# A change to a kernel

A Trainium2 kernel in Tile for eight cores. Each change is traced through the code before it is run; then its result is given, and at the end why.

## The kernel

This version passes the check below.

~~~python
import numpy as np
from concourse import mybir
import concourse.bass as bass
F32 = mybir.dt.float32
BF = mybir.dt.bfloat16
U32 = mybir.dt.uint32
U16 = mybir.dt.uint16
AF = mybir.ActivationFunctionType
OP = mybir.AluOpType
AX = mybir.AxisListType
def input_shard_spec():
    return {"x": (("core_a", "core_b", "hbm"), None, None, None)}
def _consts():
    p = np.arange(128)
    eye = np.eye(128, dtype=np.float32)
    off = {}
    cols = []
    n = 0
    def put(name, a):
        nonlocal n
        off[name] = (n, n + a.shape[1])
        cols.append(a.astype(np.float32))
        n += a.shape[1]
    put("I", eye)
    put("IH", 0.5 * eye)
    put("IQ", 0.25 * eye)
    put("ONE", np.ones((128, 128)))
    i2 = (p[:, None] % 64 == np.arange(64)[None]).astype(np.float32)
    put("NEG", -64.0 * i2)
    put("I2", i2)
    put("BO", -0.5 * (p[:, None] // 64 == p[None] // 64))
    put("MK", (p[:, None] % 8 == np.arange(8)[None]).astype(np.float32))
    sel = np.zeros((128, 8, 128), np.float32)
    for q in range(128):
        sel[q, (q % 64) // 8, (q // 64) * 64:(q // 64) * 64 + 64] = 1
    put("SEL", sel.reshape(128, 1024))
    r = np.zeros((128, 2, 128), np.float32)
    r[np.arange(48), 0, np.arange(48)] = 1
    r[np.arange(48), 1, 64 + np.arange(48)] = 1
    put("R", r.reshape(128, 256))
    cb = np.concatenate(cols, 1)
    import ml_dtypes
    cb = cb.astype(ml_dtypes.bfloat16)
    cmb = ((p[:, None] % 64 == p[None] % 64) & (p[:, None] % 64 < 48)) / 16.0
    cf = np.concatenate([eye, (p % 64)[:, None], cmb], 1).astype(np.float32)
    return cb, off, cf
def kernel(tc, ins, outs):
    nc = tc.nc
    out = outs[0][:, :, :, :]
    pe, act, dve, pool, sp = nc.tensor, nc.scalar, nc.vector, nc.gpsimd, nc.sync
    cbn, off, cfn = _consts()
    cbd = nc.inline_tensor(cbn, "kcb")
    cfd = nc.inline_tensor(cfn, "kcf")
    ins = {k: v[tuple(slice(None) for _ in v.shape)] for k, v in ins.items()}
    x = ins["x"]
    with tc.tile_pool(name="c", bufs=1) as cp, tc.tile_pool(name="w", bufs=2) as wp, \
            tc.tile_pool(name="z", bufs=2, space=bass.MemoryType.PSUM) as zp, \
            tc.tile_pool(name="ps", bufs=6, space=bass.MemoryType.PSUM) as pp:
        def ps(name):
            return pp.tile([128, 512], F32, name=name, tag="w")
        x2 = cp.tile([96, 2, 32, 32], BF, name="x2")
        xs = x.rearrange("b c h w -> c b (h w)")
        for d in range(2):
            (sp if d == 0 else act).dma_start(out=x2[48 * d:48 * d + 48].rearrange("c b h w -> c b (h w)"), in_=xs)
        cb = cp.tile([128, cbn.shape[1]], BF, name="cb")
        prm = cp.tile([128, 24], BF, name="prm")
        dve.memset(prm[:], 0.0)
        fw = cp.tile([48, 48], BF, name="fw")
        sp.dma_start(out=fw[:], in_=ins["L0_conv_fc1_w"])
        col = {}
        def pcol(name, key, rows, eng, n):
            i = len(col)
            col[name] = i
            for r0 in rows:
                eng.dma_start(out=prm[r0:r0 + n, i:i + 1], in_=ins[key].unsqueeze(1))
        pcol("fs", "L0_conv_fc1_s", (0,), act, 48)
        pcol("fb", "L0_conv_fc1_b", (0,), act, 48)
        pcol("ft", "L0_conv_fc1_t", (0,), act, 48)
        sp.dma_start(out=cb[:], in_=cbd[:])
        cf = cp.tile([128, cfn.shape[1]], F32, name="cf")
        sp.dma_start(out=cf[:], in_=cfd[:])
        ewt = cp.tile([96, 96], BF, name="ewt")
        act.dma_start(out=ewt[:], in_=ins["L0_conv_ew"])
        pcol("es", "L0_conv_es", (0,), act, 96)
        pcol("eb", "L0_conv_eb", (0,), act, 96)
        pcol("et", "L0_conv_et", (0,), act, 96)
        f2w = cp.tile([48, 96], BF, name="f2w")
        sp.dma_start(out=f2w[:], in_=ins["L0_conv_fc2_w"])
        wraw = cp.tile([128, 4 * 864], BF, name="wraw")
        for d, k in enumerate(("L1_conv_w_f", "L1_conv_w_b")):
            src = ins[k].rearrange("(g o) i a b -> o g (i a b)", g=4)
            dst = wraw[:].rearrange("p (g f) -> p g f", g=4)
            pool.dma_start(out=dst[64 * d:64 * d + 48], in_=src)
        pcol("s2", "L0_conv_fc2_s", (0, 64), pool, 48)
        pcol("b2", "L0_conv_fc2_b", (0, 64), pool, 48)
        pcol("t2", "L0_conv_fc2_t", (0, 64), pool, 48)
        pcol("ga", "L1_conv_gamma", (0, 64), pool, 48)
        pcol("be", "L1_conv_beta", (0, 64), pool, 48)
        wpj = cp.tile([48, 128], BF, name="wpj")
        dve.memset(wpj[:], 0.0)
        sp.dma_start(out=wpj[:].rearrange("o (d c) -> o d c", d=2)[:, :, 0:48],
                     in_=ins["L1_conv_w_proj"].rearrange("o (d c) -> o d c", d=2))
        def C(name, rows=slice(None), shape=None):
            a, b = off[name]
            return cb[rows, a:b]
        def P(name, n=128):
            return prm[0:n, col[name]:col[name] + 1]
        I = C("I")
        IF = cf[:, 0:128]
        jcol = cf[:, 128:129]
        CMB = cf[:, 129:257]
        x1 = cp.tile([128, 32, 2, 34], BF, name="x1")
        hs = cp.tile([128, 32, 2, 34], BF, name="hs")
        WX = cp.tile([128, 3, 4, 128], BF, name="WX")
        WH = cp.tile([128, 3, 4, 128], BF, name="WH")
        BT = cp.tile([128, 2, 8, 128], BF, name="BT")
        WcT = cp.tile([96, 3, 128], BF, name="WcT")
        F = cp.tile([96, 2, 128], BF, name="F")
        PJ = cp.tile([128, 2, 128], BF, name="PJ")
        xn = cp.tile([128, 2, 8, 48], F32, name="xn")
        pool.memset(WcT[:], 0.0)
        pool.memset(BT[:], 0.0)
        pool.memset(F[:], 0.0)
        pool.memset(WX[:], 0.0)
        pool.memset(WH[:], 0.0)
        pool.memset(x1[:], 0.0)
        pool.memset(x1[32:64], 0.5)
        pool.memset(hs[:], 0.0)
        pool.memset(PJ[:], 0.0)
        weffb = cp.tile([48, 49], F32, name="weffb")
        dve.tensor_scalar(weffb[:, 0:48], fw[:], P("fs", 48), None, OP.mult)
        dve.tensor_scalar(weffb[:, 48:49], P("fb", 48), P("fs", 48), P("ft", 48), OP.mult, OP.add)
        whm = cp.tile([48, 96], BF, name="whm")
        dve.tensor_copy(whm[:, 0:48], weffb[:, 0:48])
        dve.tensor_tensor(whm[:, 48:96], weffb[:, 0:48], whm[:, 0:48], OP.subtract)
        db = cp.tile([48, 48], F32, name="db")
        dgb = cp.tile([48, 2, 48], BF, name="dgb")
        dve.tensor_scalar(db[:], IF[0:48, 0:48], weffb[:, 48:49], None, OP.mult)
        dve.tensor_copy(dgb[:, 0], db[:])
        dve.tensor_tensor(dgb[:, 1], db[:], dgb[:, 0], OP.subtract)
        pw = ps("pw")
        pe.matmul(pw[0:96, 0:48], lhsT=whm[:], rhs=I[0:48, 0:48], start=True, stop=True)
        W1T = cp.tile([96, 48], BF, name="W1T")
        act.copy(W1T[:], pw[0:96, 0:48])
        x2v = x2[:].rearrange("c b (wr r) (wc k) -> c b wr r wc k", wr=4, wc=4)
        WR = [(0, 3), (1, 2)]
        xw = cp.tile([96, 2, 8, 2, 64], BF, name="xw")
        for hf in range(2):
            for w in range(2):
                for b in range(2):
                    o_ = xw[:, hf, 4 * b:4 * b + 4, w, :].rearrange("p q (r k) -> p r q k", r=8)
                    i_ = x2v[:, b, WR[hf][w]]
                    if hf == 1:
                        pool.tensor_copy(o_, i_)
                    elif w == 0:
                        dve.tensor_copy(o_, i_)
                    else:
                        act.copy(o_, i_)
        def pair_ap(hf, p):
            return xw[:, hf, p].rearrange("p w n -> p (w n)")
        ss = cp.tile([128, 16], F32, name="ss")
        nods = []
        for hf in range(2):
            nd = ps("nd")
            ndv = nd[:, 0:384].rearrange("p (q c) -> p q c", q=8)
            for j in range(2):
                pe.matmul(ndv, lhsT=C("ONE")[0:48], rhs=dgb[:, j].unsqueeze(1).to_broadcast([48, 8, 48]),
                          start=(j == 0), stop=False, skip_group_check=True)
            for p in range(8):
                pe.matmul(ndv[:, p], lhsT=pair_ap(hf, p), rhs=W1T[:], start=False, stop=True, skip_group_check=True)
            sq = wp.tile([128, 384], F32, name="sq")
            act.activation(sq[:], nd[:, 0:384], AF.Square)
            dve.tensor_reduce(ss[:, hf * 8:hf * 8 + 8], sq[:].rearrange("p (q c) -> p q c", q=8), AX.X, OP.add)
            nods.append(ndv)
        mx = cp.tile([128, 16], F32, name="mx")
        rn = cp.tile([128, 16], F32, name="rn")
        sqv = cp.tile([128, 16], F32, name="sqv")
        dve.tensor_scalar(mx[:], ss[:], 1e-24, None, OP.max)
        act.activation(mx[:], mx[:], AF.Sqrt)
        dve.reciprocal(rn[:], mx[:])
        dve.tensor_scalar(sqv[:], ss[:], 1e24, 1.0, OP.mult, OP.min)
        Gs = []
        for hf in range(2):
            dve.tensor_tensor(xn[:, hf], nods[hf], rn[:, hf * 8:hf * 8 + 8].unsqueeze(2).to_broadcast([128, 8, 48]), OP.mult)
            Dq = wp.tile([128, 8, 64], BF, name="Dq")
            pool.tensor_tensor(Dq[:], C("I2").unsqueeze(1).to_broadcast([128, 8, 64]),
                               sqv[:, hf * 8:hf * 8 + 8].unsqueeze(2).to_broadcast([128, 8, 64]), OP.mult)
            pt = ps("pt")
            ptv = pt[:].rearrange("p (q n) -> p q n", q=8)
            for p in range(8):
                for w in range(2):
                    r = slice(64 * w, 64 * w + 64)
                    pe.matmul(ptv[64 * w:64 * w + 48, p], lhsT=xn[r, hf, p, :], rhs=IF[r, r], start=True, stop=True)
            xnT = wp.tile([128, 8, 64], F32, name="xnT")
            for w in range(2):
                r = slice(64 * w, 64 * w + 48)
                (act.copy if w == 0 else dve.tensor_copy)(xnT[r], ptv[r])
            G = ps("G")
            Gv = G[:].rearrange("p (q m) -> p q m", q=8)
            pe.matmul(Gv, lhsT=I, rhs=C("NEG").unsqueeze(1).to_broadcast([128, 8, 64]), start=True, stop=False, skip_group_check=True)
            pe.matmul(Gv, lhsT=C("BO"), rhs=Dq[:], start=False, stop=False, skip_group_check=True)
            for p in range(8):
                for w in range(2):
                    a = xnT[64 * w:64 * w + 48, p]
                    pe.matmul(Gv[64 * w:64 * w + 64, p], lhsT=a, rhs=a, start=False, stop=True, skip_group_check=True)
            Gs.append(Gv)
        esb = cp.tile([96, 1], F32, name="esb")
        dve.tensor_scalar(esb[:], P("eb", 96), P("es", 96), P("et", 96), OP.mult, OP.add)
        pe1 = ps("pe1")
        for j in range(2):
            pe.matmul(pe1[0:48, j * 96:j * 96 + 96], lhsT=ewt[:, 48 * j:48 * j + 48], rhs=I[0:96, 0:96], start=True, stop=True)
        eT = cp.tile([48, 3, 96], F32, name="eT")
        act.copy(eT[:, 2], pe1[0:48, 0:96])
        act.copy(eT[:, 1], pe1[0:48, 96:192])
        dve.tensor_tensor(eT[:, 0], eT[:, 2], eT[:, 1], OP.subtract)
        pe2 = ps("pe2")
        for j in range(3):
            pe.matmul(pe2[0:96, 49 * j:49 * j + 49], lhsT=eT[:, j], rhs=weffb[:], start=True, stop=True)
        wc = cp.tile([96, 3, 49], F32, name="wc")
        dve.tensor_scalar(wc[:].rearrange("p a b -> p (a b)"), pe2[0:96, 0:147], P("es", 96), None, OP.mult)
        whl = cp.tile([96, 3, 96], BF, name="whl")
        dve.tensor_copy(whl[:, :, 0:48], wc[:, :, 0:48])
        dve.tensor_tensor(whl[:, :, 48:96], wc[:, :, 0:48], whl[:, :, 0:48], OP.subtract)
        bA = cp.tile([96, 1], F32, name="bA")
        dve.tensor_tensor(bA[:], wc[:, 2, 48:49], esb[:], OP.add)
        pe3 = ps("pe3")
        for j in range(3):
            pe.matmul(pe3[0:96, 96 * j:96 * j + 96], lhsT=whl[:, j], rhs=I[0:96, 0:96], start=True, stop=True)
        act.copy(WcT[:, :, 0:96], pe3[0:96, 0:288].rearrange("p (a b) -> p a b", a=3))
        f2s = cp.tile([48, 96], BF, name="f2s")
        dve.tensor_scalar(f2s[:], f2w[:], P("s2", 48), None, OP.mult)
        be2 = cp.tile([112, 1], F32, name="be2")
        dve.tensor_scalar(be2[:], P("b2", 112), P("s2", 112), P("t2", 112), OP.mult, OP.add)
        pf = ps("pf")
        pe.matmul(pf[0:96, 0:48], lhsT=f2s[:], rhs=I[0:48, 0:48], start=True, stop=True)
        act.copy(F[:, 0, 0:48], pf[0:96, 0:48])
        act.copy(F[:, 1, 64:112], pf[0:96, 0:48])
        pj = ps("pj")
        pe.matmul(pj[:, 0:48], lhsT=wpj[:], rhs=C("IH")[0:48, 0:48], start=True, stop=True)
        act.copy(PJ[0:48, 0, 0:48], pj[0:48, 0:48])
        act.copy(PJ[64:112, 0, 64:112], pj[64:112, 0:48])
        act.copy(PJ[0:48, 1, 64:112], pj[0:48, 0:48])
        act.copy(PJ[64:112, 1, 0:48], pj[64:112, 0:48])
        def l0_half(hf):
            Gv = Gs[hf]
            v8 = wp.tile([128, 8, 8], F32, name="v8")
            i8 = wp.tile([128, 8, 8], U32, name="i8")
            for p in range(8):
                dve.max(v8[:, p], Gv[:, p])
            for p in range(8):
                dve.max_index(i8[:, p], v8[:, p], Gv[:, p])
            ib = wp.tile([128, 64], BF, name="ib")
            dve.tensor_copy(ib[:], i8[:].rearrange("p a b -> p (a b)"))
            pi = ps("pi")
            for w in range(2):
                r = slice(64 * w, 64 * w + 64)
                pe.matmul(pi[r, 0:64], lhsT=ib[r, :], rhs=I[r, r], start=True, stop=True)
            D = wp.tile([128, 8, 64], BF, name="D")
            dve.tensor_tensor(D[:], pi[:, 0:64].unsqueeze(1).to_broadcast([128, 8, 64]),
                              C("MK").unsqueeze(2).to_broadcast([128, 8, 64]), OP.mult)
            for q in range(2):
                pb = ps("pbt")
                for p in range(4):
                    pe.matmul(pb[:, p * 96:p * 96 + 96], lhsT=pair_ap(hf, 4 * q + p), rhs=WcT[:, 1, 0:96], start=True, stop=True)
                act.copy(BT[:, hf, 4 * q:4 * q + 4, 0:96], pb[:, 0:384].rearrange("p (a b) -> p a b", a=4))
            gs = wp.tile([96, 2, 512], BF, name="gs")
            for w in range(2):
                pself = ps("pself")
                for b in range(2):
                    pe.matmul(pself[:, 256 * b:256 * b + 256], lhsT=WcT[:, 2], rhs=x2v[:, b, WR[hf][w]].rearrange("c r w k -> c (r w k)"), start=True, stop=True)
                act.activation(gs[:, w], pself[0:96, :], AF.Gelu, bias=bA[:])
            hm = wp.tile([96, 2, 2, 8, 32], BF, name="hm")
            for p in range(8):
                b, wc_ = divmod(p, 4)
                pb = ps("pbc")
                pe.matmul(pb[:], lhsT=C("SEL")[:, 128 * p:128 * p + 128], rhs=D[:].rearrange("p a b -> p (a b)"), start=True, stop=True)
                OH = wp.tile([128, 512], BF, name="OH")
                dve.tensor_scalar(OH[:], pb[:], jcol, None, OP.is_equal)
                gl = wp.tile([96, 2, 512], BF, name="gl")
                for w in range(2):
                    r = slice(64 * w, 64 * w + 64)
                    pg = ps("pg")
                    pe.matmul(pg[:].rearrange("p (k n) -> p k n", k=8), lhsT=WcT[:, 0],
                              rhs=xw[:, hf, p, w].unsqueeze(1).to_broadcast([96, 8, 64]),
                              start=True, stop=False, skip_group_check=True)
                    pe.matmul(pg[:], lhsT=BT[r, hf, p], rhs=OH[r, :], start=False, stop=True, skip_group_check=True)
                    act.activation(gl[:, w], pg[0:96, :], AF.Gelu, bias=bA[:])
                t1 = wp.tile([96, 2, 256], BF, name="t1")
                dve.tensor_tensor(t1[:], gl[:, :, 0:256], gl[:, :, 256:512], OP.max)
                t2 = wp.tile([96, 2, 128], BF, name="t2")
                dve.tensor_tensor(t2[:], t1[:, :, 0:128], t1[:, :, 128:256], OP.max)
                for w in range(2):
                    dve.tensor_tensor(hm[:, w, b, :, 8 * wc_:8 * wc_ + 8],
                                      t2[:, w, 0:64].rearrange("p (r c) -> p r c", r=8),
                                      t2[:, w, 64:128].rearrange("p (r c) -> p r c", r=8), OP.max)
            hmf = hm[:].rearrange("p w b r k -> p w (b r k)")
            dve.tensor_tensor(hmf, hmf, gs[:], OP.max)
            for sw in range(2):
                po = ps("po")
                for k in range(2):
                    w = k ^ sw
                    pe.matmul(po[:], lhsT=F[:, k], rhs=hmf[:, w], start=(k == 0), stop=False, skip_group_check=True)
                for k in range(2):
                    w = k ^ sw
                    for b in range(2):
                        pe.matmul(po[:, 256 * b:256 * b + 256], lhsT=C("R")[0:48, 128 * k:128 * k + 128],
                                  rhs=x2v[0:48, b, WR[hf][w]].rearrange("c r w k -> c (r w k)"), start=False, stop=(k == 1), skip_group_check=True)
                for k in range(2):
                    wr = WR[hf][k ^ sw]
                    rows = slice(64 * k, 64 * k + 48)
                    src = po[rows, :].rearrange("p (b r w) -> p r b w", b=2, r=8)
                    if k == 0:
                        dst = x1[rows, 8 * wr:8 * wr + 8, :, 1:33]
                    else:
                        s0 = 31 - 8 * wr
                        dst = x1[rows, s0 - 7:s0 + 1, :, 1:33][:, ::-1]
                    for b in range(2):
                        if k == 0:
                            act.activation(dst[:, :, b], src[:, :, b], AF.Identity, bias=be2[rows])
                        else:
                            dve.tensor_scalar(dst[:, :, b], src[:, :, b], be2[rows], None, OP.add)
        l0_half(0)
        for d, k in enumerate(("L1_conv_b_f", "L1_conv_b_b")):
            bsrc = ins[k].rearrange("(u g o) -> u g o", u=1, g=4)
            sp.dma_start(out=WX[48:49, 1, :, 64 * d:64 * d + 48], in_=bsrc)
            sp.dma_start(out=WX[49:50, 1, 2, 64 * d:64 * d + 48], in_=bsrc[:, 2])
        GORD = [0, 1, 2, 3]
        for xh, Wd in ((0, WX), (1, WH)):
            for kw in range(3):
                pl = ps("pl")
                for g in range(4):
                    o0 = g * 864 + xh * 432
                    sc = ("IH" if g != 2 else "I") if xh == 0 else ("IQ" if g != 2 else "IH")
                    for d in range(2):
                        r = slice(64 * d, 64 * d + 48)
                        src = wraw[r, o0:o0 + 432].rearrange("p (i k) -> p i k", k=9)[:, :, 3 + kw]
                        pe.matmul(pl[r, g * 48:g * 48 + 48], lhsT=src, rhs=C(sc)[r, 64 * d:64 * d + 48], start=True, stop=True)
                plv = pl[:, 0:192].rearrange("p (g o) -> p g o", g=4)
                act.copy(Wd[0:48, kw, :, 0:48], plv[0:48])
                dve.tensor_copy(Wd[64:112, kw, :, 64:112], plv[64:112])
        l0_half(1)
        ysb = cp.tile([128, 2, 16, 32], BF, name="ysb")
        pool.memset(ysb[96:128], 0.0)
        st6 = cp.tile([112, 4, 6], F32, name="st6")
        T = wp.tile([112, 4, 64], F32, name="T")
        dve.memset(T[:], 0.0)
        z = None
        yp = None
        for t in range(32):
            if t % 2 == 0:
                z = zp.tile([128, 2, 4, 64], F32, name="z")
                for g in range(4):
                    for kw in (1, 0, 2):
                        pe.matmul(z[:, :, g].rearrange("p s (b w) -> p s b w", b=2), lhsT=WX[0:112, kw, g], rhs=x1[0:112, t:t + 2, :, kw:kw + 32],
                                  start=(kw == 1 and g == 0), stop=False, skip_group_check=True)
            zt = z[:, t % 2]
            if t > 0:
                for g in range(4):
                    for kw in range(3):
                        pe.matmul(zt[:, g].rearrange("p (b w) -> p b w", b=2), lhsT=WH[0:112, kw, g], rhs=hs[0:112, t - 1, :, kw:kw + 32],
                                  start=False, stop=(kw == 2), skip_group_check=True)
            og = wp.tile([112, 64], F32, name="og")
            act.activation(T[:, 0:3], zt[0:112, 0:3], AF.Tanh)
            act.activation(og[:], zt[0:112, 3], AF.Tanh)
            uv = wp.tile([112, 2, 64], F32, name="uv")
            dve.scalar_tensor_tensor(uv[:], T[:, 0:2], 1.0, T[:, 2:4], OP.add, OP.mult)
            Tn = wp.tile([112, 4, 64], F32, name="T")
            dve.scalar_tensor_tensor(Tn[:, 3], uv[:, 1], 0.5, uv[:, 0], OP.mult, OP.add)
            th = wp.tile([112, 64], F32, name="th")
            act.activation(th[:], Tn[:, 3], AF.Tanh, scale=0.5)
            dve.scalar_tensor_tensor(hs[0:112, t, :, 1:33], og[:].rearrange("p (b w) -> p b w", b=2), 1.0,
                                     th[:].rearrange("p (b w) -> p b w", b=2), OP.add, OP.mult)
            T = Tn
            if t >= 16:
                s = t - 16
                if s % 4 == 0:
                    yp = ps("yp")
                yv = yp[:, 64 * (s % 4):64 * (s % 4) + 64].rearrange("p (b w) -> p b w", b=2)
                pe.matmul(yv, lhsT=PJ[0:112, 0], rhs=hs[0:112, t, :, 1:33], start=True, stop=False, skip_group_check=True)
                pe.matmul(yv, lhsT=PJ[0:112, 1], rhs=hs[0:112, 31 - t, :, 1:33], start=False, stop=True, skip_group_check=True)
                if s % 4 == 3:
                    dve.bn_stats(st6[:, s // 4], yp[0:112, 0:256])
                    act.copy(ysb[0:112, :, s - 3:s + 1, :].rearrange("p b s w -> p s b w"),
                             yp[0:112, 0:256].rearrange("p (s b w) -> p s b w", s=4, b=2))
        mv = cp.tile([112, 2], F32, name="mv")
        dve.bn_aggr(mv[:], st6[:])
        msq = cp.tile([112, 1], F32, name="msq")
        dve.tensor_tensor(msq[:], mv[:, 0:1], mv[:, 0:1], OP.mult)
        snd = cp.tile([128, 2], F32, name="snd")
        dve.memset(snd[:], 0.0)
        dve.tensor_copy(snd[0:112, 0:1], mv[:, 0:1])
        dve.tensor_tensor(snd[0:112, 1:2], mv[:, 1:2], msq[:], OP.add)
        xg = cp.tile([128, 2, 16, 32], BF, name="xg")
        dve.memset(xg[:], 0.0)
        for b in range(2):
            pool.tensor_copy(xg[0:112, b], x1[0:112, 16:32, b, 1:33])
        ally = cp.tile([128, 8, 1024], BF, name="ally")
        allx = cp.tile([128, 8, 1024], BF, name="allx")
        alls = cp.tile([128, 8, 2], F32, name="alls")
        with tc.collective(replica_groups=[list(range(8))], shared_outs=[ally[:], allx[:], alls[:]], sems=3) as cc:
            inc0 = cc.remote_dma_broadcast_einops(allx[:], xg[:].rearrange("p b s w -> p (b s w)"), remote_sem=cc.sems[0], repeat="R p f -> S p R f")
            inc1 = cc.remote_dma_broadcast_einops(ally[:], ysb[:].rearrange("p b s w -> p (b s w)"), remote_sem=cc.sems[1], repeat="R p f -> S p R f")
            inc2 = cc.remote_dma_broadcast_einops(alls[:], snd[:], remote_sem=cc.sems[2], repeat="R p f -> S p R f")
            cc.wait_inc(cc.sems[0], 16, acquire=[allx[:]])
            cc.wait_inc(cc.sems[1], 16, acquire=[ally[:]])
            cc.wait_inc(cc.sems[2], 16, acquire=[alls[:]])
        ssum = cp.tile([128, 2], F32, name="ssum")
        dve.tensor_reduce(ssum[:], alls[:].rearrange("p r f -> p f r"), AX.X, OP.add)
        pst = ps("pst")
        pe.matmul(pst[:, 0:2], lhsT=CMB, rhs=ssum[:], start=True, stop=True)
        gst = cp.tile([128, 2], F32, name="gst")
        dve.tensor_copy(gst[:], pst[:, 0:2])
        va = cp.tile([128, 4], F32, name="va")
        dve.tensor_tensor(va[:, 0:1], gst[:, 0:1], gst[:, 0:1], OP.mult)
        dve.tensor_tensor(va[:, 1:2], gst[:, 1:2], va[:, 0:1], OP.subtract)
        dve.tensor_scalar(va[:, 1:2], va[:, 1:2], 1e-5, None, OP.add)
        mh = cp.tile([128, 1], F32, name="mh")
        dve.memset(mh[:], -0.5)
        pool.tensor_tensor(va[:, 2:3], va[:, 1:2], mh[:], OP.pow)
        sb = cp.tile([128, 2], F32, name="sb")
        dve.tensor_tensor(sb[:, 0:1], va[:, 2:3], P("ga"), OP.mult)
        dve.tensor_tensor(va[:, 3:4], sb[:, 0:1], gst[:, 0:1], OP.mult)
        dve.tensor_tensor(sb[:, 1:2], P("be"), va[:, 3:4], OP.subtract)
        ov = out.rearrange("(r b) c h w -> c r b (h w)", r=8)
        for r in range(8):
            yr = wp.tile([112, 1024], BF, name="yr")
            act.activation(yr[:], ally[0:112, r], AF.Relu, scale=sb[0:112, 0:1], bias=sb[0:112, 1:2])
            fr = wp.tile([112, 2, 16, 32], BF, name="fr")
            dve.tensor_tensor(fr[0:48].rearrange("p b s w -> p (b s w)"), yr[0:48], allx[0:48, r], OP.add)
            for b in range(2):
                a0 = yr[64:112, 512 * b:512 * b + 512].rearrange("p (s w) -> p s w", s=16)
                a1 = allx[64:112, r, 512 * b:512 * b + 512].rearrange("p (s w) -> p s w", s=16)
                dve.tensor_tensor(fr[64:112, b][:, ::-1], a0, a1, OP.add)
            sp.dma_start(out=ov[:, r, :, 512:1024], in_=fr[0:48].rearrange("p b s w -> p b (s w)"))
            act.dma_start(out=ov[:, r, :, 0:512], in_=fr[64:112].rearrange("p b s w -> p b (s w)"))
~~~

## The check

Each version is built for the chip and then run in the instruction-level simulator with its race detector on. The run must end, and the outputs must be finite and agree with the reference within bounds. A version can fail by a data race, a semaphore race, a deadlock, NaN or inf, wrong values, a read of memory that it has not written, or a refusal by the build. The simulator fills memory that was never written with NaN and refuses most reads of bytes that still belong to an earlier tile. Tile gives a tile its slot at its first write; tiles of one tag take their slots in the order in which the code first writes them, while other ready work may be reordered; a deadlock over slots is found when the kernel is built.

## Change 1, to the kernel above

~~~diff
--- before.py
+++ after.py
@@ -33,6 +33,7 @@
     sel = np.zeros((128, 8, 128), np.float32)
     for q in range(128):
         sel[q, (q % 64) // 8, (q // 64) * 64:(q // 64) * 64 + 64] = 1
+    nA = n
     put("SEL", sel.reshape(128, 1024))
     r = np.zeros((128, 2, 128), np.float32)
     r[np.arange(48), 0, np.arange(48)] = 1
@@ -43,68 +44,71 @@
     cb = cb.astype(ml_dtypes.bfloat16)
     cmb = ((p[:, None] % 64 == p[None] % 64) & (p[:, None] % 64 < 48)) / 16.0
     cf = np.concatenate([eye, (p % 64)[:, None], cmb], 1).astype(np.float32)
-    return cb, off, cf
+    return cb, off, cf, nA
 def kernel(tc, ins, outs):
     nc = tc.nc
     out = outs[0][:, :, :, :]
     pe, act, dve, pool, sp = nc.tensor, nc.scalar, nc.vector, nc.gpsimd, nc.sync
-    cbn, off, cfn = _consts()
+    cbn, off, cfn, nA = _consts()
     cbd = nc.inline_tensor(cbn, "kcb")
     cfd = nc.inline_tensor(cfn, "kcf")
     ins = {k: v[tuple(slice(None) for _ in v.shape)] for k, v in ins.items()}
     x = ins["x"]
     with tc.tile_pool(name="c", bufs=1) as cp, tc.tile_pool(name="w", bufs=2) as wp, \
             tc.tile_pool(name="z", bufs=2, space=bass.MemoryType.PSUM) as zp, \
-            tc.tile_pool(name="ps", bufs=6, space=bass.MemoryType.PSUM) as pp:
+            tc.tile_pool(name="pw", bufs=1, space=bass.MemoryType.PSUM) as pw_pool, \
+            tc.tile_pool(name="ps", bufs=3, space=bass.MemoryType.PSUM) as pp:
         def ps(name):
             return pp.tile([128, 512], F32, name=name, tag="w")
+        act.preload_act_table_set("sqrt_and_others")
         x2 = cp.tile([96, 2, 32, 32], BF, name="x2")
         xs = x.rearrange("b c h w -> c b (h w)")
-        for d in range(2):
-            (sp if d == 0 else act).dma_start(out=x2[48 * d:48 * d + 48].rearrange("c b h w -> c b (h w)"), in_=xs)
+        sp.dma_start(out=x2[0:48].rearrange("c b h w -> c b (h w)"), in_=xs)
+        act.dma_start(out=x2[48:96].rearrange("c b h w -> c b (h w)"), in_=xs)
         cb = cp.tile([128, cbn.shape[1]], BF, name="cb")
-        prm = cp.tile([128, 24], BF, name="prm")
-        dve.memset(prm[:], 0.0)
         fw = cp.tile([48, 48], BF, name="fw")
+        cf = cp.tile([128, cfn.shape[1]], F32, name="cf")
+        prm = {}
+        def pcol(name, key, rows, eng, n):
+            t_ = cp.tile([128, 1], BF, name="prm_" + name)
+            prm[name] = t_
+            if len(rows) == 2:
+                dve.memset(t_[:], 0.0)
+            for r0 in rows:
+                eng.dma_start(out=t_[r0:r0 + n], in_=ins[key].unsqueeze(1))
         sp.dma_start(out=fw[:], in_=ins["L0_conv_fc1_w"])
-        col = {}
-        def pcol(name, key, rows, eng, n):
-            i = len(col)
-            col[name] = i
-            for r0 in rows:
-                eng.dma_start(out=prm[r0:r0 + n, i:i + 1], in_=ins[key].unsqueeze(1))
         pcol("fs", "L0_conv_fc1_s", (0,), act, 48)
-        pcol("fb", "L0_conv_fc1_b", (0,), act, 48)
-        pcol("ft", "L0_conv_fc1_t", (0,), act, 48)
-        sp.dma_start(out=cb[:], in_=cbd[:])
-        cf = cp.tile([128, cfn.shape[1]], F32, name="cf")
+        pcol("fb", "L0_conv_fc1_b", (0,), sp, 48)
+        pcol("ft", "L0_conv_fc1_t", (0,), sp, 48)
+        sp.dma_start(out=cb[:, 0:nA], in_=cbd[:, 0:nA])
         sp.dma_start(out=cf[:], in_=cfd[:])
         ewt = cp.tile([96, 96], BF, name="ewt")
-        act.dma_start(out=ewt[:], in_=ins["L0_conv_ew"])
-        pcol("es", "L0_conv_es", (0,), act, 96)
-        pcol("eb", "L0_conv_eb", (0,), act, 96)
-        pcol("et", "L0_conv_et", (0,), act, 96)
+        pool.dma_start(out=ewt[:], in_=ins["L0_conv_ew"])
+        pcol("es", "L0_conv_es", (0,), pool, 96)
+        pcol("eb", "L0_conv_eb", (0,), pool, 96)
+        pcol("et", "L0_conv_et", (0,), pool, 96)
+        sp.dma_start(out=cb[:, nA:], in_=cbd[:, nA:])
         f2w = cp.tile([48, 96], BF, name="f2w")
         sp.dma_start(out=f2w[:], in_=ins["L0_conv_fc2_w"])
         wraw = cp.tile([128, 4 * 864], BF, name="wraw")
         for d, k in enumerate(("L1_conv_w_f", "L1_conv_w_b")):
             src = ins[k].rearrange("(g o) i a b -> o g (i a b)", g=4)
             dst = wraw[:].rearrange("p (g f) -> p g f", g=4)
-            pool.dma_start(out=dst[64 * d:64 * d + 48], in_=src)
-        pcol("s2", "L0_conv_fc2_s", (0, 64), pool, 48)
-        pcol("b2", "L0_conv_fc2_b", (0, 64), pool, 48)
-        pcol("t2", "L0_conv_fc2_t", (0, 64), pool, 48)
-        pcol("ga", "L1_conv_gamma", (0, 64), pool, 48)
-        pcol("be", "L1_conv_beta", (0, 64), pool, 48)
+            sp.dma_start(out=dst[64 * d:64 * d + 48], in_=src)
+        pcol("s2", "L0_conv_fc2_s", (0, 64), sp, 48)
+        pcol("b2", "L0_conv_fc2_b", (0, 64), sp, 48)
+        pcol("t2", "L0_conv_fc2_t", (0, 64), sp, 48)
         wpj = cp.tile([48, 128], BF, name="wpj")
         dve.memset(wpj[:], 0.0)
         sp.dma_start(out=wpj[:].rearrange("o (d c) -> o d c", d=2)[:, :, 0:48],
                      in_=ins["L1_conv_w_proj"].rearrange("o (d c) -> o d c", d=2))
+        pcol("ga", "L1_conv_gamma", (0, 64), sp, 48)
+        pcol("be", "L1_conv_beta", (0, 64), sp, 48)
         def C(name, rows=slice(None), shape=None):
             a, b = off[name]
             return cb[rows, a:b]
         def P(name, n=128):
-            return prm[0:n, col[name]:col[name] + 1]
+            return prm[name][0:n]
         I = C("I")
         IF = cf[:, 0:128]
         jcol = cf[:, 128:129]
@@ -114,18 +118,21 @@
         WX = cp.tile([128, 3, 4, 128], BF, name="WX")
         WH = cp.tile([128, 3, 4, 128], BF, name="WH")
         BT = cp.tile([128, 2, 8, 128], BF, name="BT")
-        WcT = cp.tile([96, 3, 128], BF, name="WcT")
+        WcT = cp.tile([98, 3, 128], BF, name="WcT")
+        xw = cp.tile([98, 2, 8, 2, 64], BF, name="xw")
         F = cp.tile([96, 2, 128], BF, name="F")
         PJ = cp.tile([128, 2, 128], BF, name="PJ")
         xn = cp.tile([128, 2, 8, 48], F32, name="xn")
         pool.memset(WcT[:], 0.0)
-        pool.memset(BT[:], 0.0)
+        pool.memset(xw[96:98], 1.0)
+        pool.memset(BT[:, :, :, 96:128], 0.0)
         pool.memset(F[:], 0.0)
+        pool.memset(x1[32:64], 0.5)
+        for t_ in (x1, hs):
+            v_ = t_[:].rearrange("p s b w -> p (s b) w")
+            pool.memset(v_[0:128, :, 0:34:33], 0.0)
         pool.memset(WX[:], 0.0)
         pool.memset(WH[:], 0.0)
-        pool.memset(x1[:], 0.0)
-        pool.memset(x1[32:64], 0.5)
-        pool.memset(hs[:], 0.0)
         pool.memset(PJ[:], 0.0)
         weffb = cp.tile([48, 49], F32, name="weffb")
         dve.tensor_scalar(weffb[:, 0:48], fw[:], P("fs", 48), None, OP.mult)
@@ -144,11 +151,10 @@
         act.copy(W1T[:], pw[0:96, 0:48])
         x2v = x2[:].rearrange("c b (wr r) (wc k) -> c b wr r wc k", wr=4, wc=4)
         WR = [(0, 3), (1, 2)]
-        xw = cp.tile([96, 2, 8, 2, 64], BF, name="xw")
         for hf in range(2):
             for w in range(2):
                 for b in range(2):
-                    o_ = xw[:, hf, 4 * b:4 * b + 4, w, :].rearrange("p q (r k) -> p r q k", r=8)
+                    o_ = xw[0:96, hf, 4 * b:4 * b + 4, w, :].rearrange("p q (r k) -> p r q k", r=8)
                     i_ = x2v[:, b, WR[hf][w]]
                     if hf == 1:
                         pool.tensor_copy(o_, i_)
@@ -157,7 +163,7 @@
                     else:
                         act.copy(o_, i_)
         def pair_ap(hf, p):
-            return xw[:, hf, p].rearrange("p w n -> p (w n)")
+            return xw[0:96, hf, p].rearrange("p w n -> p (w n)")
         ss = cp.tile([128, 16], F32, name="ss")
         nods = []
         for hf in range(2):
@@ -218,15 +224,19 @@
             pe.matmul(pe2[0:96, 49 * j:49 * j + 49], lhsT=eT[:, j], rhs=weffb[:], start=True, stop=True)
         wc = cp.tile([96, 3, 49], F32, name="wc")
         dve.tensor_scalar(wc[:].rearrange("p a b -> p (a b)"), pe2[0:96, 0:147], P("es", 96), None, OP.mult)
-        whl = cp.tile([96, 3, 96], BF, name="whl")
+        whl = cp.tile([96, 3, 98], BF, name="whl")
+        dve.memset(whl[:, 1, 96:98], 0.0)
         dve.tensor_copy(whl[:, :, 0:48], wc[:, :, 0:48])
         dve.tensor_tensor(whl[:, :, 48:96], wc[:, :, 0:48], whl[:, :, 0:48], OP.subtract)
         bA = cp.tile([96, 1], F32, name="bA")
         dve.tensor_tensor(bA[:], wc[:, 2, 48:49], esb[:], OP.add)
+        for j in (0, 2):
+            dve.tensor_copy(whl[:, j, 96:97], bA[:])
+            dve.tensor_tensor(whl[:, j, 97:98], bA[:], whl[:, j, 96:97], OP.subtract)
         pe3 = ps("pe3")
         for j in range(3):
-            pe.matmul(pe3[0:96, 96 * j:96 * j + 96], lhsT=whl[:, j], rhs=I[0:96, 0:96], start=True, stop=True)
-        act.copy(WcT[:, :, 0:96], pe3[0:96, 0:288].rearrange("p (a b) -> p a b", a=3))
+            pe.matmul(pe3[0:98, 96 * j:96 * j + 96], lhsT=whl[:, j], rhs=I[0:96, 0:96], start=True, stop=True)
+        act.copy(WcT[:, :, 0:96], pe3[0:98, 0:288].rearrange("p (a b) -> p a b", a=3))
         f2s = cp.tile([48, 96], BF, name="f2s")
         dve.tensor_scalar(f2s[:], f2w[:], P("s2", 48), None, OP.mult)
         be2 = cp.tile([112, 1], F32, name="be2")
@@ -261,14 +271,15 @@
             for q in range(2):
                 pb = ps("pbt")
                 for p in range(4):
-                    pe.matmul(pb[:, p * 96:p * 96 + 96], lhsT=pair_ap(hf, 4 * q + p), rhs=WcT[:, 1, 0:96], start=True, stop=True)
+                    pe.matmul(pb[:, p * 96:p * 96 + 96], lhsT=pair_ap(hf, 4 * q + p), rhs=WcT[0:96, 1, 0:96], start=True, stop=True)
                 act.copy(BT[:, hf, 4 * q:4 * q + 4, 0:96], pb[:, 0:384].rearrange("p (a b) -> p a b", a=4))
             gs = wp.tile([96, 2, 512], BF, name="gs")
             for w in range(2):
                 pself = ps("pself")
                 for b in range(2):
-                    pe.matmul(pself[:, 256 * b:256 * b + 256], lhsT=WcT[:, 2], rhs=x2v[:, b, WR[hf][w]].rearrange("c r w k -> c (r w k)"), start=True, stop=True)
-                act.activation(gs[:, w], pself[0:96, :], AF.Gelu, bias=bA[:])
+                    pe.matmul(pself[:, 256 * b:256 * b + 256].rearrange("p (r q k) -> p r q k", r=8, q=4), lhsT=WcT[:, 2],
+                              rhs=xw[:, hf, 4 * b:4 * b + 4, w].rearrange("p q (r k) -> p r q k", r=8), start=(b == 0), stop=True, skip_group_check=True)
+                act.activation(gs[:, w], pself[0:96, :], AF.Gelu)
             hm = wp.tile([96, 2, 2, 8, 32], BF, name="hm")
             for p in range(8):
                 b, wc_ = divmod(p, 4)
@@ -281,10 +292,10 @@
                     r = slice(64 * w, 64 * w + 64)
                     pg = ps("pg")
                     pe.matmul(pg[:].rearrange("p (k n) -> p k n", k=8), lhsT=WcT[:, 0],
-                              rhs=xw[:, hf, p, w].unsqueeze(1).to_broadcast([96, 8, 64]),
+                              rhs=xw[:, hf, p, w].unsqueeze(1).to_broadcast([98, 8, 64]),
                               start=True, stop=False, skip_group_check=True)
                     pe.matmul(pg[:], lhsT=BT[r, hf, p], rhs=OH[r, :], start=False, stop=True, skip_group_check=True)
-                    act.activation(gl[:, w], pg[0:96, :], AF.Gelu, bias=bA[:])
+                    act.activation(gl[:, w], pg[0:96, :], AF.Gelu)
                 t1 = wp.tile([96, 2, 256], BF, name="t1")
                 dve.tensor_tensor(t1[:], gl[:, :, 0:256], gl[:, :, 256:512], OP.max)
                 t2 = wp.tile([96, 2, 128], BF, name="t2")
@@ -338,39 +349,50 @@
                 plv = pl[:, 0:192].rearrange("p (g o) -> p g o", g=4)
                 act.copy(Wd[0:48, kw, :, 0:48], plv[0:48])
                 dve.tensor_copy(Wd[64:112, kw, :, 64:112], plv[64:112])
-        l0_half(1)
         ysb = cp.tile([128, 2, 16, 32], BF, name="ysb")
         pool.memset(ysb[96:128], 0.0)
         st6 = cp.tile([112, 4, 6], F32, name="st6")
-        T = wp.tile([112, 4, 64], F32, name="T")
-        dve.memset(T[:], 0.0)
-        z = None
+        Cc = wp.tile([112, 64], F32, name="Cc")
+        dve.memset(Cc[:], 0.0)
         yp = None
+        zb = [None, None]
+        BW = "p (b w) -> p b w"
+        GSRC = {"f": (0, 0), "o": (0, 1), "i": (1, 0), "g": (1, 1)}
+        GW = {"i": 0, "f": 1, "g": 2, "o": 3}
+        warm = pw_pool.tile([128, 512], F32, name="warm")
         for t in range(32):
-            if t % 2 == 0:
-                z = zp.tile([128, 2, 4, 64], F32, name="z")
-                for g in range(4):
+            if t == 8:
+                l0_half(1)
+            if t % 4 == 0:
+                zb = [zp.tile([128, 4, 2, 64], F32, name="zfo"), zp.tile([128, 4, 2, 64], F32, name="zig")]
+                for gi, g in enumerate("fgio"):
+                    bk, ix = GSRC[g]
                     for kw in (1, 0, 2):
-                        pe.matmul(z[:, :, g].rearrange("p s (b w) -> p s b w", b=2), lhsT=WX[0:112, kw, g], rhs=x1[0:112, t:t + 2, :, kw:kw + 32],
-                                  start=(kw == 1 and g == 0), stop=False, skip_group_check=True)
-            zt = z[:, t % 2]
+                        pe.matmul(zb[bk][:, :, ix].rearrange("p s (b w) -> p s b w", b=2), lhsT=WX[0:112, kw, GW[g]],
+                                  rhs=x1[0:112, t:t + 4, :, kw:kw + 32], start=(kw == 1 and gi < 2), stop=False, skip_group_check=True)
+            zt = [zb[0][:, t % 4], zb[1][:, t % 4]]
             if t > 0:
-                for g in range(4):
+                for g in "figo":
+                    bk, ix = GSRC[g]
                     for kw in range(3):
-                        pe.matmul(zt[:, g].rearrange("p (b w) -> p b w", b=2), lhsT=WH[0:112, kw, g], rhs=hs[0:112, t - 1, :, kw:kw + 32],
+                        pe.matmul(zt[bk][:, ix].rearrange(BW, b=2), lhsT=WH[0:112, kw, GW[g]], rhs=hs[0:112, t - 1, :, kw:kw + 32],
                                   start=False, stop=(kw == 2), skip_group_check=True)
+            pe.matmul(warm[:, 0:256], lhsT=I, rhs=cb[:, 0:256], start=True, stop=True)
+            tf = wp.tile([112, 64], F32, name="tf")
+            tig = wp.tile([112, 2, 64], F32, name="tig")
             og = wp.tile([112, 64], F32, name="og")
-            act.activation(T[:, 0:3], zt[0:112, 0:3], AF.Tanh)
-            act.activation(og[:], zt[0:112, 3], AF.Tanh)
-            uv = wp.tile([112, 2, 64], F32, name="uv")
-            dve.scalar_tensor_tensor(uv[:], T[:, 0:2], 1.0, T[:, 2:4], OP.add, OP.mult)
-            Tn = wp.tile([112, 4, 64], F32, name="T")
-            dve.scalar_tensor_tensor(Tn[:, 3], uv[:, 1], 0.5, uv[:, 0], OP.mult, OP.add)
+            act.activation(tf[:], zt[0][0:112, 0], AF.Tanh)
+            act.activation(tig[:], zt[1][0:112], AF.Tanh)
+            act.activation(og[:], zt[0][0:112, 1], AF.Tanh)
+            vv = wp.tile([112, 64], F32, name="vv")
+            uu = wp.tile([112, 64], F32, name="uu")
+            dve.scalar_tensor_tensor(vv[:], tf[:], 1.0, Cc[:], OP.add, OP.mult)
+            dve.scalar_tensor_tensor(uu[:], tig[:, 0], 1.0, tig[:, 1], OP.add, OP.mult)
+            Cc = wp.tile([112, 64], F32, name="Cc")
+            dve.scalar_tensor_tensor(Cc[:], vv[:], 0.5, uu[:], OP.mult, OP.add)
             th = wp.tile([112, 64], F32, name="th")
-            act.activation(th[:], Tn[:, 3], AF.Tanh, scale=0.5)
-            dve.scalar_tensor_tensor(hs[0:112, t, :, 1:33], og[:].rearrange("p (b w) -> p b w", b=2), 1.0,
-                                     th[:].rearrange("p (b w) -> p b w", b=2), OP.add, OP.mult)
-            T = Tn
+            act.activation(th[:], Cc[:], AF.Tanh, scale=0.5)
+            dve.scalar_tensor_tensor(hs[0:112, t, :, 1:33], og[:].rearrange(BW, b=2), 1.0, th[:].rearrange(BW, b=2), OP.add, OP.mult)
             if t >= 16:
                 s = t - 16
                 if s % 4 == 0:
~~~

### Trace

**Step 1, the diff in order.**
- `_consts` returns `nA`, the column where `SEL` starts.
- PSUM pools: `z` bufs 2 is kept, `pw` bufs 1 is new, `ps` falls from 6 to 3.
- `act.preload_act_table_set(...)` is added.
- `prm` becomes one [128,1] tile per parameter. The `cb` load is split at `nA`. Several loads change queue.
- `WcT` and `xw` grow to 98 partitions. Memsets of `x1`, `hs` and `BT` shrink.
- `whl` grows to 98 columns and carries `bA`. The Gelu calls lose their bias.
- `pself` reads `xw`, with `start=(b == 0)`.
- `l0_half(1)` moves into the loop at t == 8.
- `z` becomes `zfo` and `zig`, four steps each. A `warm` matmul is added. `T` becomes `tf`, `tig`, `Cc`.

**Step 2, PSUM space.** `zfo` and `zig` are [128,4,2,64] F32: 512 words, 2048 bytes, one bank each. Under separate names with bufs 2 they take 4 banks. `warm` takes 1 and `ps` takes 3. The sum is 8 of 8 banks, so it fits exactly.

**Step 3, can three `ps` slots deadlock?** First writes come in this order: `pw`, `nd0`, `nd1`, `pt0`, `G0`, `pt1`, `G1`, `pe1`, and so on.
- `pw` is freed by the `W1T` copy, and `nd0` and `nd1` then stay live. `pt0` takes the third slot.
- `G0` needs a slot. `nd0` is last read by `dve.tensor_tensor(xn[:, hf], nods[hf], ...)`, which precedes `pt0`'s matmuls, so one is free.
- `pt1` takes a slot after `xn[:, 1]` frees `nd1` or the `xnT` copies free `pt0`. `G1` takes the other.
- From then `G0` and `G1` are held and one slot remains. `pe1`, `pe2`, `pe3`, `pf`, `pj` each end with copies that need no later `ps` tile, so they pass through it one at a time.

In `l0_half(0)` the `max_index` calls free `G0` before `pi`, leaving two slots with `G1` held. Trip p=0: `pbc` in one, `pg` w=0 in the other; `OH` frees `pbc`, and `pg` w=1 takes that. Its operands `OH`, `BT` and `xw` are ready. Trip 7 is the same. `po` and `pl` need one at a time. No holder waits on a later tile.

**Step 4, `G1` held until t == 8.** Do trips 0 to 7 ask for `ps`? Only `yp` does, under `if t >= 16`. `l0_half(1)` then drains `G1`, and `yp` begins later with nothing else live. No cycle.

**Step 5, does x1 exist before each read?** Half 0 has `WR[0] = (0, 3)`. With k=0 it writes rows 0:8 and 24:32. With k=1, `s0 = 31 - 8 * wr` gives 24:32 and 0:8. The reads `x1[0:112, t:t + 4, ...]` at t=0 and 4 cover rows 0 to 7. At t=8 `l0_half(1)` is traced first and writes 8:24 on both sides, so t=8 to 20 are served; t=28 reads 28:32 from half 0. Program order gives Tile the dependency.

**Step 6, the smaller memsets.** x1 partitions 48:64 come from `pool.memset(x1[32:64], 0.5)`; 0:48 and 64:112 in columns 1:33 come from `l0_half`. Columns 0 and 33 come from `0:34:33`, which selects two indices. Every read stops at partition 112. The pads of channels 32:48, formerly 0.5, become 0, which is zero padding. The bias rows 48 and 49 are used only at kw=1, columns 1:33, still 0.5.

For `hs`, the DVE write `hs[0:112, t, :, 1:33]` includes partitions 48:64, and step t reads only t-1. At t=16 `31 - t` is 15, already written. Rows 48:64 have zero weight columns, so z, `Cc` and `hs` there are 0, not NaN. `BT` columns 0:96 come from the ACT copies and 96:128 from the memset.

**Step 7, bias folded into the matmul.** `whl[:, j, 96:98]` is written for j=0 and 2 with the high part and remainder of `bA`, and for j=1 with zero. `pe3[0:98, ...]` has lhsT [96,98] and rhs [96,96], a legal shape. The copy fills all 98 rows of `WcT`. Rows 96:98 of `xw` are 1.0, so `pg` and `pself` gain `bA` once. The `BT` product uses `WcT[0:96, 1` and `pair_ap` uses `xw[0:96`, both K=96. The broadcast is [98,8,64], matching.

**Step 8, `pself` with start only at b == 0.** Would b=1 add to stale data? The PSUM page of the Trainium skill says a first matmul clears the bits of the whole bank over the quadrants written, and a later one overwrites where the bit is clear. Columns 256:512 are clear, so b=1 overwrites. Element order: `xw` was filled as "p r q k" from the same window, so out `(r q k)` equals the former `c (r w k)`.

**Step 9, the two z banks.** Order "fgio": f at gi=0 starts `zfo`; g at gi=1 starts `zig`. i and o follow with start False into disjoint columns whose bits are clear: overwrite, then add for kw 0 and 2. Each x matmul is [112,4,2,32], N=256, within one bank. Recurrent matmuls add. PE and ACT on one bank are serialized by Tile.

**Step 10, gate arithmetic.** `GW` keeps i, f, g, o as 0 to 3. `tf` reads f, `tig[:, 0]` i, `tig[:, 1]` g, `og` o. `vv=(f+1)*C`, `uu=(i+1)*g`, `Cc=0.5*vv+uu`: the former formula. The old `Cc` is read by `vv` before the new tile's write; bufs 2 holds both.

**Step 11, parameters and loads.** Two-row parameters are memset first, so `P("s2", 112)` and `P("ga")` read written rows. One-row ones are read only over 48 or 96 rows. Separate names are taken to give separate slots. If the DMA from sp needed a cast it would be illegal on HWDGE, but `x`, `fw` and `f2w` already go to BF tiles through sp without one; `wraw`'s source dtype is not printed. nA = 4·128+64+64+128+8 = 776, so `cb[:, 0:256]` for `warm` and `C("I")` lie in the first load, `SEL` and `R` in the second. `warm` has PE as its only writer and is never read.

**Step 12, forecast.** No fault was found. The riskiest new access is the four-step z read of x1 across the moved `l0_half(1)`; `if t == 8:` ahead of the new `zb` closes it. The three-slot `ps` pool is closed by the `xn` read that frees `nd0`. What remains open is the unseen preload call and name tagging. The forecast is a pass.

Verdict before the run: it passes the check (chance of passing: 80 in 100).

### Result

The version passed the check.

## Why change 1 passed

A near version read memory that it had not written, or went out of bounds:

~~~text
concourse.bass_interp.WorkerFailure: Worker process crashed during simulation: 1 (exit code 1), 2 (exit code 1), 3 (exit code 1), 4 (exit code 1), 5 (exit code 1), 6 (exit code 1), 7 (exit code 1)
Worker 1 raised RuntimeError: Attempt to read data for sbuf tensor prm_ga_151 (id: 23) accessed memory that's partially uninitialized
(The other workers' errors are in this exception's `raised`, and on stderr.)
~~~

From that version to this one:

~~~diff
--- before.py
+++ after.py
@@ -73,4 +73,6 @@
             t_ = cp.tile([128, 1], BF, name="prm_" + name)
             prm[name] = t_
+            if len(rows) == 2:
+                dve.memset(t_[:], 0.0)
             for r0 in rows:
                 eng.dma_start(out=t_[r0:r0 + n], in_=ins[key].unsqueeze(1))
@@ -122,6 +124,4 @@
         PJ = cp.tile([128, 2, 128], BF, name="PJ")
         xn = cp.tile([128, 2, 8, 48], F32, name="xn")
-        for nm in ("s2", "b2", "t2"):
-            dve.memset(prm[nm][32:64], 0.0)
         pool.memset(WcT[:], 0.0)
         pool.memset(xw[96:98], 1.0)
~~~

The riskiest spot for uninitialized bytes is the split of `prm` into one tile per parameter. The passing kernel cleared all of it with `dve.memset(prm[:], 0.0)`. `pcol` with rows `(0, 64)` and n = 48 loads only partitions 0 to 47 and 64 to 111, while `P("ga")` and `P("be")` default to n = 128. Partitions 48 to 63 and 112 to 127 would then be unwritten. The lines `if len(rows) == 2:` and `dve.memset(t_[:], 0.0)` write all 128 partitions before the loads, and Tile orders the loads after them.

The near version cleared only `prm[nm][32:64]` for s2, b2 and t2, and nothing for ga or be. Its message names `prm_ga_151` as partially uninitialized, which fits `P("ga")` in the product that makes `sb[:, 0:1]`. The rule, that a version can fail by a read of never-written bytes, comes from the check and the message. That partial memset also followed the loads in program order, so it would have zeroed loaded channels 32 to 47: likely wrong values, though the run stopped at the refused read and compared no outputs. In this version the memset precedes them.

On a chip. No chip run of this version is shown, and a pass in the simulator leaves that open.

The trace in hindsight. The forecast was right. Step 11 decided it: "Two-row parameters are memset first" is exactly what the near version lacked. Step 6 has false words: "step t reads only t-1". From t = 16 the `yp` matmuls also read `hs` at t and at `31 - t`; both are written by then (t just before, `31 - t` at most 15), so the conclusion stands.

The other counts hold: 4 + 1 + 3 = 8 banks, nA = 776, N = 256. Step 11 guessed that separate names give separate slots, and left open `wraw`'s source dtype on the sp queue. Step 12 left the preload call open. The pass settles these for the build and simulator only.

To carry over. When one cleared parameter tile is split into many, compare for each the partitions its loads write with the partitions its widest read covers, and see that any clearing comes before the loads.
